# A change to a kernel

A Trainium2 kernel in raw Bass. Each change is traced through the code before it is run; then its result is given, and at the end why.

## The inputs

From the reference program:

~~~python
kernel_name = 'mk_xattn_ffn_d1_seqx_r8_98c636'
~~~

The reference program's inputs, by name, type and shape:

~~~text
x: float32 [4, 256, 128]
ctx_2048: float32 [4, 512, 256]
L0_xattn_Wq: float32 [128, 1024]
L0_xattn_Wkv: float32 [256, 2048]
L0_xattn_null_kv: float32 [2, 64]
L0_xattn_Wout: float32 [1024, 128]
L0_xattn_ln_scale: float32 [128]
L0_xattn_ln_bias: float32 [128]
L0_ffn_ln1_w: float32 [128]
L0_ffn_ln2_w: float32 [128]
L0_ffn_wq: float32 [128, 128]
L0_ffn_wk: float32 [128, 64]
L0_ffn_wv: float32 [128, 64]
L0_ffn_wo: float32 [128, 128]
L0_ffn_router_w: float32 [128, 8]
L0_ffn_w_gate: float32 [8, 128, 448]
L0_ffn_w_up: float32 [8, 128, 448]
L0_ffn_w_down: float32 [8, 448, 128]
~~~

## The kernel

This version passes the check below. Parts that the changes do not touch are left out, as marked.

~~~python
from contextlib import ExitStack
import concourse.bass as bass
from concourse import mybir
F32 = mybir.dt.float32
F32R = mybir.dt.float32r
BF16 = mybir.dt.bfloat16
U32 = mybir.dt.uint32
ALU = mybir.AluOpType
ACT = mybir.ActivationFunctionType
AX_X = mybir.AxisListType.X
P = 128
BANK = 512
B, N, D = 4, 256, 128
TOK = B * N
TT = TOK // P
QT = N // P
M, C = 512, 256
KT = M // P
CT = C // P
# ... lines 20 to 26 stand in the diff
E, HID = 8, 448
PAIRS = E // 2
SLABS = 2 * HID // P
# ... lines 30 to 32 left out
def f(ap):
    return ap.bitcast(F32)
def in_tiles(dram):
    return dram.rearrange("b (t p) d -> p (b t) d", p=P)
class Kernel:
    pass
def token_stats(dve, tiles, src, stats, mean_var, done, aggregated):
    for t in tiles:
        last = dve.bn_stats(stats[:, t, :], src(t))
# ... lines 42 to 44 left out
        last = dve.bn_aggr(mean_var[:, t, :], stats[:, t, :])
    last.then_inc(done, 1)
HP = H // 2
NP = B * HP
# ... lines 49 to 73 left out
        last = act.activation(k.cT_hi[:, i, :], src[:, :], ACT.Copy)
    elif kind == "k":
        last = act.activation(k.keys_hi[:, i, :], src[:, :], ACT.Copy)
    else:
        last = act.activation(values_of(k, i, t, 0), by_head(src[:, :]), ACT.Copy)
# ... lines 79 to 83 left out
        last = dve.tensor_tensor(k.cT_lo[:, i, :], src[:, :], f(k.cT_hi[:, i, :]), ALU.subtract)
    elif kind == "k":
        last = dve.tensor_tensor(k.keys_lo[:, i, :], src[:, :], f(k.keys_hi[:, i, :]), ALU.subtract)
    else:
        last = dve.tensor_tensor(values_of(k, i, t, 1), by_head(src[:, :]), f(values_of(k, i, t, 0)), ALU.subtract)
    last.then_inc(k.first_lo, 1)
def load_and_split(nc, k, dram):
    with ExitStack() as ctx:
        def sb(name, shape, dt=F32):
            return ctx.enter_context(nc.sbuf_tensor(name, shape, dt))
        def sem(name):
            return ctx.enter_context(nc.semaphore(name))
# ... lines 96 to 116 left out
        xn_ready, xnT_ps, xnT_ready, xnT_hi = sem("xn_ready"), sem("xnT_ps"), sem("xnT_ready"), sem("xnT_hi_s")
# ... lines 118 to 120 left out
        block = ctx.enter_context(nc.Block())
# ... lines 122 to 125 left out
        def _(sp):
            sp.dma_start(k.x[:, :, :], in_tiles(dram["x"])).then_inc(x_in, 16)
            sp.dma_start(k.ident[:, :], dram["identity"]).then_inc(const_in, 16)
            sp.dma_start(k.ctx_raw[:, :, :], dram["ctx_2048"][0, :, :].rearrange("(t p) c -> p t c", p=P)).then_inc(k.ctx_in, 16)
            for cols, done in ((KEY_COLS, wk_in), (VALUE_COLS, wv_in)):
                sp.dma_start(wkv_raw[:, :, cols], dram["L0_xattn_Wkv"][:, cols].rearrange("(c p) n -> p c n", p=P)).then_inc(done, 16)
                if cols is KEY_COLS:
                    sp.dma_start(wq_raw[:, :, :], dram["L0_xattn_Wq"].rearrange("c (h d) -> c h d", h=H)).then_inc(wq_in, 16)
            sp.dma_start(wout_raw[:, :, :], dram["L0_xattn_Wout"].rearrange("(p r) d -> r p d", r=P)).then_inc(wout_in, 16)
# ... lines 135 to 164 left out
        def _(pool):
            pool.memset(k.one[:, :], 1.0)
            pool.memset(k.inv_root[:, :], -0.5)
            pool.memset(nv_diag[:, :, :], 0.0).then_inc(diag_zero, 1)
            pool.wait_ge(x_var, 2)
            pool.tensor_scalar(shifted[:, :], mean_var[:, :, 1], LN_EPS, 1.0, ALU.add, ALU.mult).then_inc(x_shifted, 1)
            pool.wait_ge(x_shifted, 1)
            pool.tensor_tensor(rstd[:, :], shifted[:, :], k.inv_root[:, :].broadcast_to([P, TT]), ALU.pow).then_inc(x_rstd, 1)
            pool.wait_ge(wq_hi_s, 1)
            pool.tensor_tensor(k.wq_lo[:, :, :], wq_raw[:, :, :], f(k.wq_hi[:, :, :]), ALU.subtract)
            pool.wait_ge(wout_hi_s, 1)
            pool.tensor_tensor(k.wout_lo[:, :, :], wout_raw[:, :, :], f(k.wout_hi[:, :, :]), ALU.subtract)
# ... lines 177 to 216 left out
        def _(pe):
            def unit(n):
                _, out = first(n)
# ... lines 220 to 266 left out
        last = pe.transpose(out[:, t * P:(t + 1) * P], k.yT[:, b % 2, t * P:(t + 1) * P], k.ident[:, :])
# ... lines 268 to 271 left out
        last = pe.transpose(out[:, t * P:(t + 1) * P], k.h_rms[:, t, :], k.ident[:, :])
# ... lines 273 to 290 left out
def copy_qkv(act, k, b, src):
# ... lines 292 to 296 left out
    act.activation(k.qk[:, :, :, :], tokens[:, :, 0:FH + KV, :], ACT.Copy)
    act.activation(raw_values(k, b), tokens[:, :, FH + KV:, :], ACT.Copy).then_inc(k.qkv_s, 1)
def y_moments(dve, k, b):
    dve.wait_ge(k.y_tok_s, b + 1)
    token_stats(dve, tiles_of(b), lambda t: k.y_tok[:, t % QT, :], k.stats_y, k.mv_y, k.y_var, 2 * b + 2)
def add_residual(dve, k, b):
    for t in tiles_of(b):
        last = dve.scalar_tensor_tensor(k.y_tok[:, t % QT, :], k.y_tok[:, t % QT, :], k.mv_y[:, t, 0:1], k.scale_row[:, :],
                                        ALU.subtract, ALU.mult)
# ... lines 306 to 311 stand in the diff
    last.then_inc(k.x1_s, 1)
def x1_moments(dve, k, b):
# ... lines 314 to 320 left out
        last = dve.tensor_scalar(k.h_rms[:, t % QT, :], k.x1[:, t, :], k.mv_x[:, t, 0:1], k.to_h[:, t:t + 1], ALU.subtract, ALU.mult)
# ... lines 322 to 328 left out
    ins.then_inc(k.dve_step, 1)
    dve.wait_ge(k.dve_step, k.dve_steps)
# ... lines 331 to 336 stand in the diff
        last = engine.tensor_tensor(out[:, :, :, a:a + HD // 2], src[:, :, :, c:c + HD // 2],
                                    sin[:, :, :, a:a + HD // 2].broadcast_to([P, QT, n, HD // 2]), ALU.mult)
    link(engine, k, last)
    link(engine, k, engine.tensor_tensor(src, src, cos.broadcast_to([P, QT, n, HD]), ALU.mult))
    engine.tensor_tensor(dst, src, out, ALU.add).then_inc(done, 1)
def rotate_queries(dve, k, b):
    rotate(dve, k, b, slice(0, FH), rotated_queries(k, b), linked_dve, k.q_done)
def rotate_keys(pool, k, b):
    rotate(pool, k, b, slice(FH, FH + KV), rotated_keys(k, b), linked, k.k_done)
# ... lines 346 to 348 left out
def scale_y(pool, k, b):
    t = slice(b * QT, (b + 1) * QT)
    pool.wait_ge(k.y_var, 2 * b + 2)
    inverse_root(pool, k, k.rstd_y[:, t], k.mv_y[:, t, 1], RMS_EPS).then_inc(k.y_rstd, 1)
def scale_x1(pool, k, b):
    t = slice(b * QT, (b + 1) * QT)
    pool.wait_ge(k.x1_var, 2 * b + 2)
    linked(pool, k, inverse_root(pool, k, k.rstd_x[:, t], k.mv_x[:, t, 1], LN_EPS))
    linked(pool, k, pool.tensor_tensor(k.square[:, t], k.rstd_x[:, t], k.rstd_x[:, t], ALU.mult))
    linked(pool, k, pool.tensor_tensor(k.var_z[:, t], k.square[:, t], k.mv_x[:, t, 1], ALU.mult))
def scale_h(pool, k, b):
    t = slice(b * QT, (b + 1) * QT)
    linked(pool, k, inverse_root(pool, k, k.rms_z[:, t], k.var_z[:, t], RMS_EPS))
    pool.tensor_tensor(k.to_h[:, t], k.rms_z[:, t], k.rstd_x[:, t], ALU.mult).then_inc(k.to_h_s, 1)
def split_hT(pool, k, b):
    pool.wait_ge(k.hT_s, b + 1)
    if b:
# ... lines 366 to 396 stand in the diff
            sem(n) for n in ("p_exp", "e0_s", "total_s", "rinv_s", "p0_s", "p_norm_s"))
        t_ps, t_hi_s, t_lo_s = sem("t_ps"), sem("t_hi_s"), sem("t_lo_s")
        o_ps, o_raw_s, o_sum_s, o_hi_s, o_lo_s = sem("o_ps"), sem("o_raw_s"), sem("o_sum_s"), sem("o_hi_s"), sem("o_lo_s")
        p0_ps, p0_copied, p0_lo_s, y_ps, y_first = (
            sem(n) for n in ("p0_ps", "p0_copied", "p0_lo_s", "y_ps", "y_first"))
        c_ps, c_hi_s, c_lo_s = sem("c_ps"), sem("c_hi_s"), sem("c_lo_s")
        k_ps, k_hi_s, k_lo_s = sem("k_ps"), sem("k_hi_s"), sem("k_lo_s")
        v_ps, v_raw_s, v_hi_s, v_lo_s = sem("v_ps"), sem("v_raw_s"), sem("v_hi_s"), sem("v_lo_s")
        AHEAD = HP // 2
        QUART = 4
        STEPS = range(-2, NP + 3)
# ... lines 408 to 428 left out
        def rows(i):
            return slice(i * DH, (i + 1) * DH)
        def columns(g):
# ... lines 432 to 437 stand in the diff
            sp.dma_start(k.bias_row[:, :], dram["L0_xattn_ln_bias"].partition_broadcast(P)).then_inc(bias_in, 16)
            at = 0
            for name, heads in (("L0_ffn_wq", FH), ("L0_ffn_wk", KV), ("L0_ffn_wv", KV)):
                sp.dma_start(k.wqkv[:, at:at + heads, :], dram[name].rearrange("c (h d) -> c h d", d=HD)).then_inc(w_in, 16)
                at += heads
            sp.dma_start(k.ln1_col[:, :], dram["L0_ffn_ln1_w"].rearrange("(d o) -> d o", o=1)).then_inc(w_in, 16)
            sp.dma_start(k.scale_row[:, :], dram["L0_xattn_ln_scale"].partition_broadcast(P)).then_inc(tables_in, 16)
            for table, name in ((k.cos, "rope_cos"), (k.sin, "rope_sin")):
                sp.dma_start(table[:, :, :], dram[name].rearrange("(t p) d -> p t d", p=P)).then_inc(tables_in, 16)
            sp.dma_start(k.wo[:, :], dram["L0_ffn_wo"]).then_inc(tables_in, 16)
            sp.dma_start(k.router[:, :], dram["L0_ffn_router_w"]).then_inc(tables_in, 16)
            sp.dma_start(k.ln2_row[:, :], dram["L0_ffn_ln2_w"].partition_broadcast(P)).then_inc(tables_in, 16)
            sp.dma_start(k.iota[:, :], dram["expert_ids"].partition_broadcast(P)).then_inc(tables_in, 16)
            for b in range(1, B):
                if b >= 2:
# ... lines 453 to 458 stand in the diff
                if not 0 <= g < NP:
                    return
# ... lines 461 to 463 left out
                elif g >= 1:
                    pe.wait_ge(q_lo_s, g)
# ... lines 466 to 578 left out
            def finish_batch(s):
                if not any(finishing(s, step) is not None for step in (Y_TURN, H_TURN, QKV)):
                    return
                pe.wait_ge(o_raw_s, min(2 * s, 2 * NP))
# ... lines 583 to 586 left out
                if finishing(s, H_TURN) is not None:
# ... lines 588 to 594 stand in the diff
                scores(s + 1, 1)
# ... lines 596 to 610 left out
                weighted_values(s, 0)
# ... lines 612 to 617 stand in the diff
                if not 0 <= g < NP:
# ... lines 619 to 622 left out
                act.activation(q_hi[:, g % 2, :], unit_bank[:, 0:N], ACT.Copy).then_inc(q_hi_s, 1)
# ... lines 624 to 689 left out
            def y_copy(s):
# ... lines 691 to 693 left out
                act.wait_ge(y_ps, m + 1)
# ... lines 695 to 701 stand in the diff
                exponential(s + 1, 0, 0)
# ... lines 703 to 721 left out
                context_head(s, 0)
# ... lines 723 to 728 stand in the diff
                if not 0 <= g < NP:
                    return
                dve.wait_ge(q_hi_s, g + 1)
                if g >= 2:
                    dve.wait_ge(s_ps, 4 * (g - 1))
                dve.tensor_tensor(q_lo[:, g % 2, :], unit_bank[:, 0:N], f(q_hi[:, g % 2, :]), ALU.subtract).then_inc(q_lo_s, 1)
# ... lines 735 to 792 left out
            def finish_early(s):
                if finishing(s, X1_MOMENTS) is not None:
                    dve.wait_ge(o_sum_s, min(2 * s - 2, 2 * NP))
                    x1_moments(dve, k, finishing(s, X1_MOMENTS))
            def y_add(s):
# ... lines 798 to 800 left out
                y = k.yT[:, m // 2 % 2, :]
# ... lines 802 to 808 stand in the diff
                maximum(s + 1, 1, 0)
# ... lines 810 to 825 left out
                maximum(s + 2, 0, 1)
# ... lines 827 to 832 stand in the diff
                if not 0 <= g < NP:
# ... lines 834 to 898 left out
            pool.wait_ge(bias_in, 16)
            pool.tensor_tensor(k.x1[:, :, :], k.x1[:, :, :], over_tiles(k.bias_row), ALU.add).then_inc(k.x_bias_s, 1)
            pool.wait_ge(w_in, 4 * 16)
            linked(pool, k, pool.tensor_tensor(k.wqkv[:, :, :], k.wqkv[:, :, :],
                                               k.ln1_col[:, :].unsqueeze(2).broadcast_to([P, FH + 2 * KV, HD]), ALU.mult))
# ... lines 904 to 910 stand in the diff
                normalise(s, 0, 1)
# ... lines 912 to 917 left out
                whole_sum(s + 1, 0)
# ... lines 919 to 924 stand in the diff
    def sem(name):
        return ctx.enter_context(nc.semaphore(name))
# ... lines 927 to 948 stand in the diff
        HELD = 4
        LANE = P // HELD
        oT = sb("oT", [P, 2, REP * N])
        M_OUT = QT * REP * HELD
        ao_sum, rinv = sb("ao_sum", [P, 2, M_OUT, HD]), sb("rinv4", [P, 2, M_OUT])
        s_pair = [bank(f"s_pair{i}", (P, REP, BANK)) for i in range(2)]
# ... lines 955 to 970 stand in the diff
            return (s // KV + 1, FEATURE_STEPS.index(s % KV)) if 0 <= s < SA - KV and s % KV in FEATURE_STEPS else None
# ... lines 972 to 991 left out
        def query_slot(b, a):
            return q_quad[:, b % 2, :, :, a, :].rearrange("p t h d -> p (t h) d")
        def query_heads(b):
# ... lines 995 to 1007 stand in the diff
                pool.wait_ge(k.k_done, b + 1)
                for a in (0, 1):
                    last = pool.tensor_scalar(key_slot(b, a), key_heads(b), 1.0, 1.0, ALU.mult, ALU.mult)
                linked(pool, k, last)
                for a in (2, 3):
                    last = pool.tensor_tensor(key_slot(b, a), key_heads(b), f(key_slot(b, 0)), ALU.subtract)
# ... lines 1014 to 1020 stand in the diff
                linked(pool, k, pool.tensor_scalar(head, raw, 1.0, 1.0, ALU.mult, ALU.mult))
                pool.tensor_tensor(tail, raw, f(head), ALU.subtract).then_inc(v_s, 1)
            def attention_out(h):
                pool.wait_ge(sum_s, h + 1)
                heads = slice(h % 2 * FH // 2, (h % 2 + 1) * FH // 2)
                for t in range(QT):
                    m = slice(t * REP * HELD, (t + 1) * REP * HELD)
                    last = pool.tensor_tensor(k.ao[:, h // 2 * QT + t, heads, :].rearrange("p (q j) d -> p j q d", j=REP),
                                              ao_sum[:, h % 2, m, :].rearrange("p (j q) d -> p j q d", j=REP),
                                              rinv[:, h % 2, m].rearrange("p (j q) -> p j q", j=REP).unsqueeze(3)
                                              .broadcast_to([P, REP, HELD, HD]), ALU.mult)
                last.then_inc(ao_s, 1)
            def query_quads(b):
# ... lines 1034 to 1040 stand in the diff
                linked(pool, k, last)
                for a in (1, 3):
                    last = pool.tensor_tensor(query_slot(b, a), q_scaled[:, :, :], f(query_slot(b, 0)), ALU.subtract)
                last.then_inc(q_quad_s, 1)
# ... lines 1045 to 1080 stand in the diff
                kind, which = holders[turn - 2]
                if kind == "probs":
# ... lines 1083 to 1085 left out
                elif kind == "features":
                    b, u = which
                    pe.wait_ge(qT_s if u < 2 else kT_s, 2 * b + u % 2 + 1)
# ... lines 1089 to 1098 left out
            def features(b, u, out):
                src = q_quad if u < 2 else k_quad
                pe.wait_ge(q_quad_s if u < 2 else k_quad_s, b + 1)
                for i in range(2):
                    g = 2 * (u % 2) + i
                    for t in range(QT):
                        last = pe.transpose(out[:, i * N + t * P:i * N + (t + 1) * P],
                                            f(src[:, b % 2, t, 4 * g:4 * g + 4, :, :]).rearrange("p h a d -> p (h a d)"),
                                            k.ident[:, :])
                last.then_inc(f_ps, 1)
            def scores(G):
# ... lines 1110 to 1112 left out
                if p == 0:
                    pe.wait_ge(qT_s, 2 * b + 2)
# ... lines 1115 to 1128 stand in the diff
            def transpose_keys0(G):
                if not 0 <= G < SA:
                    return
                out = free_bank("probs", G)
                pe.wait_ge(p_exp, G + 1)
# ... lines 1134 to 1145 left out
            def tokens_first(h):
                out = free_bank("tokens", h)
                pe.wait_ge(zero_s, 1)
                pe.wait_ge(o_s, HELD * (h + 1))
# ... lines 1150 to 1153 left out
                last.then_inc(tok_ps, 1)
            def weighted_values(G):
# ... lines 1156 to 1162 stand in the diff
                for i, x in enumerate((pT_hi, pT_lo)):
                    pe.matmul(o_bank[0:VW, :], v_all[:, b * QT, p, :], x[:, G % 2, 0:KEYS0], start=i == 0, stop=False)
                for i, x in enumerate((pT_hi, pT_lo)):
                    last = pe.matmul(keys1(o_bank[0:VW, :]), v_all[:, b * QT + 1, p, :], x[:, G % 2, KEYS0:],
# ... lines 1167 to 1196 stand in the diff
                    return
                act.wait_ge(max_s, G + 1)
                if G >= 4:
                    act.wait_ge(b_ps, G - 3)
                for j in range(REP):
                    for t in range(QT):
                        n, h = (t + 1) * P, REP * (G % KV) + j
                        last = act.activation(p_raw[:, G % 4, j, t, 0:n], s_bank[(G % 2) * REP + j][:, t * N:t * N + n], ACT.Exp,
                                              bias=neg_max[:, t, h:h + 1])
                last.then_inc(p_exp, 1)
            def probs_head(G):
# ... lines 1208 to 1214 left out
                act.activation(pT_hi[:, G % 2, KEYS0:], b_bank[:, 0:KEYS1], ACT.Copy).then_inc(b_hi_s, 1)
            def output_copy(G):
                if not 0 <= G < SA or G % 2:
                    return
                act.wait_ge(o_ps, G + 1)
                act.wait_ge(zero_s, 1)
                if G // HELD >= 2:
# ... lines 1222 to 1254 stand in the diff
                    return
                dve.wait_ge(s_ps, G + 1)
# ... lines 1257 to 1274 left out
            def output_copy(G):
# ... lines 1276 to 1279 left out
                if G // HELD >= 2:
                    dve.wait_ge(tok_ps, G // HELD - 1)
                dve.tensor_copy(lane(G), o_bank[0:VW, :]).then_inc(o_s, 1)
            def attention_sums(h):
                dve.wait_ge(tok_ps, h + 1)
                if h >= 2:
                    dve.wait_ge(ao_s, h - 1)
                out = a_of("tokens", h)[:, :].rearrange("p (m c) -> p m c", c=LANE)
# ... lines 1288 to 1318 stand in the diff
                         start=first and t == 0, stop=not first and t == 3)
    return last
def route(nc, k, dram):
    with ExitStack() as ctx:
        sb, sem, bank = stage_helpers(nc, ctx)
# ... lines 1324 to 1334 left out
        aoT_ps, aoT_s, att_ps, x2_s, sq_s, mean_s, rrms_s, h2_s, h2T_ps, h2T_s, h2T_hi_s, logit_ps, shifted_s, exp_s, step = (
            sem(f"{n}5") for n in ("aoT_ps", "aoT_s", "att_ps", "x2_s", "sq_s", "mean_s", "rrms_s", "h2_s", "h2T_ps", "h2T_s",
                                   "h2T_hi_s", "logit_ps", "shifted_s", "exp_s", "step"))
        block = ctx.enter_context(nc.Block())
# ... lines 1339 to 1341 left out
        def _(pe):
# ... lines 1343 to 1366 left out
        def _(act):
# ... lines 1368 to 1385 left out
        def _(pool):
            for i in range(2):
                t = slice(4 * i, 4 * i + 4)
                pool.wait_ge(sq_s, i + 1)
                pool.tensor_scalar(mean_sq[:, t], sum_sq[:, t], 1.0 / D, RMS_EPS, ALU.mult, ALU.add).then_inc(mean_s, 1)
                pool.wait_ge(mean_s, i + 1)
                pool.tensor_tensor(rrms[:, t], mean_sq[:, t], k.inv_root[:, :].broadcast_to([P, TT // 2]), ALU.pow).then_inc(rrms_s, 1)
            for i in range(2):
                cols = slice(i * BANK, (i + 1) * BANK)
                pool.wait_ge(h2T_hi_s, i + 1)
                pool.tensor_tensor(k.h2T_lo[:, cols], h2T[:, cols], f(k.h2T_hi[:, cols]), ALU.subtract)
        @block.vector
        def _(dve):
# ... lines 1399 to 1442 left out
    for which, name in enumerate(("L0_ffn_w_gate", "L0_ffn_w_up")):
# ... lines 1444 to 1446 left out
def split_pair(pool, k, g):
    pool.wait_ge(k.raw_in, (g + 1) * 48)
    gu_raw = k.gu_raw[:, :, :, :].rearrange("p a e m -> p a (e m)")
    pool.tensor_tensor(k.dn_hi[:, g, :, :], k.dn_raw[:, :, :], k.one[:, :].unsqueeze(2).broadcast_to([P, SLABS, D]), ALU.mult)
    pool.tensor_scalar(k.gu_hi[:, g, :, :], gu_raw, 1.0, 1.0, ALU.mult, ALU.mult).then_inc(k.hi_made, 1)
    pool.wait_ge(k.hi_made, g + 1)
    pool.tensor_tensor(k.gu_lo[:, g, :, :], gu_raw, f(k.gu_hi[:, g, :, :]), ALU.subtract)
    pool.tensor_tensor(k.dn_lo[:, g, :, :], k.dn_raw[:, :, :], f(k.dn_hi[:, g, :, :]), ALU.subtract).then_inc(k.split_s, 1)
def experts(nc, k, dram, out):
    with ExitStack() as ctx:
        sb, sem, bank = stage_helpers(nc, ctx)
# ... lines 1458 to 1476 left out
        block = ctx.enter_context(nc.Block())
# ... lines 1478 to 1483 left out
        def _(sp):
            for c in range(CH):
                sp.wait_ge(res_s[c], 1)
                sp.dma_start(in_tiles(out)[:, 4 * c:4 * c + 4, :], res[:, 4 * c:4 * c + 4, :]).then_inc(out_s, 16)
            sp.wait_ge(out_s, CH * 16)
# ... lines 1489 to 1565 left out
        def _(dve):
# ... lines 1567 to 1604 left out
def build(nc, dram, out):
    k = Kernel()
    with ExitStack() as ctx:
        def sb(name, shape, dt=F32):
            return ctx.enter_context(nc.sbuf_tensor(name, shape, dt))
        k.x, k.ident = sb("x", [P, TT, D]), sb("ident", [P, P])
# ... lines 1611 to 1617 left out
        k.early = sb("early_tokens", [P, B - 1, QT * (FH + 2 * KV) * HD])
        k.wqkv_hi, k.wqkv_lo = (sb(f"wqkv_{s}", [P, (FH + 2 * KV) * HD], F32R) for s in ("hi", "lo"))
        k.y_tok, k.h_rms, k.hT = sb("y_tok", [P, QT, D]), sb("h_rms", [P, QT, D]), sb("hT", [P, N])
        k.hT_hi, k.hT_lo = (sb(f"hT_{s}", [P, N], F32R) for s in ("hi", "lo"))
        k.qk, k.turned = (sb(n, [P, QT, FH + KV, HD]) for n in ("qk", "turned"))
        k.stats_y, k.stats_x, k.mv_y, k.mv_x = (sb(n, [P, TT, w]) for n, w in (("stats_y", 6), ("stats_x", 6), ("mv_y", 2), ("mv_x", 2)))
# ... lines 1624 to 1626 left out
        (k.y_whole, k.x_bias_s, k.y_tok_ps, k.y_tok_s, k.y_var, k.y_rstd, k.x1_s, k.x1_var, k.pool_step, k.dve_step,
         k.to_h_s, k.h_s, k.hT_ps, k.hT_s, k.hT_lo_s, k.qkv_ps, k.qkv_s, k.q_done, k.k_done) = (
# ... lines 1629 to 1658 stand in the diff
        route(nc, k, dram)
        experts(nc, k, dram, out)
# ... lines 1661 to 1672 left out
def kernel(**inputs):
# ... lines 1674 to 1678 left out
    dram = {name: nc.dram_tensor(f"in_{name}", a.shape, mybir.dt.from_np(a.dtype), kind="ExternalInput").ap()
# ... lines 1680 to 1684 left out
~~~

## The check

Each version is built for the chip and then run in the instruction-level simulator with its race detector on. The run must end, and the outputs must be finite and agree with the reference within bounds. A version can fail by a data race, a semaphore race, a deadlock, NaN or inf, wrong values, a read of memory that it has not written, or a refusal by the build. The simulator fills memory that was never written with NaN and refuses most reads of bytes that still belong to an earlier tile. The race detector takes semaphore waits and drains, with what follows from them, as order. Queue order serves between TensorE's matmuls and transposes, except in the row-tile case below; on another engine it does not order a compute instruction's write after an earlier compute instruction's read, whatever the distance. It also counts as data races, when nothing orders them, two engines on one PSUM bank and 32-partition quadrant, reads included; two matmuls from different row tiles of one tiling mode into one bank and quadrant; and two Pool instructions in which different Q7 cores both read or both write the same 16 partitions, the cores being counted from each operand's start partition. A wait on an engine's compute instruction covers its earlier compute instructions. Most reads of SBUF or PSUM bytes last written under another tensor's name are refused, padding included.

## Change 1, to the kernel above

~~~diff
--- before.py
+++ after.py
@@ -20,7 +20,7 @@
 H, DH = 16, 64
 INNER = H * DH
 X_SCALE = DH ** -0.5
-PROJ = 5
+O_KEPT = 6
 FH, KV, HD = 16, 8, 8
 REP = FH // KV
 F_SCALE = float(HD) ** -0.5
@@ -306,6 +306,7 @@
     linked_dve(dve, k, last)
     dve.wait_ge(k.y_rstd, b + 1)
     dve.wait_ge(k.x_bias_s, 1)
+    dve.wait_ge(k.tables_in, 7 * 16)
     for t in tiles_of(b):
         last = dve.scalar_tensor_tensor(k.x1[:, t, :], k.y_tok[:, t % QT, :], k.rstd_y[:, t:t + 1], k.x1[:, t, :],
                                         ALU.mult, ALU.add)
@@ -331,6 +332,7 @@
 def rotate(engine, k, b, heads, dst, link, done):
     n = heads.stop - heads.start
     engine.wait_ge(k.qkv_s, b + 1)
+    engine.wait_ge(k.tables_in, 7 * 16)
     src, out = k.qk[:, :, heads, :], k.turned[:, :, heads, :]
     sin, cos = k.sin[:, :, :].unsqueeze(2), k.cos[:, :, :].unsqueeze(2)
     for a, c in ((0, HD // 2), (HD // 2, 0)):
@@ -366,31 +368,30 @@
         pool.wait_ge(k.qkv_ps, b)
     linked(pool, k, pool.tensor_scalar(k.hT_hi[:, :], k.hT[:, :], 1.0, 1.0, ALU.mult, ALU.mult))
     pool.tensor_tensor(k.hT_lo[:, :], k.hT[:, :], f(k.hT_hi[:, :]), ALU.subtract).then_inc(k.hT_lo_s, 1)
-def cross_attention(nc, k, dram):
-    with ExitStack() as ctx:
+def attention(nc, k, dram, own, kept):
+    with ExitStack() as ctx, ExitStack() as stage, ExitStack() as room:
         def sb(name, shape, dt=F32):
-            return ctx.enter_context(nc.sbuf_tensor(name, shape, dt))
+            return room.enter_context(nc.sbuf_tensor(name, shape, dt))
         def sem(name):
             return ctx.enter_context(nc.semaphore(name))
         def bank(name):
-            return ctx.enter_context(nc.psum_tensor(name, [P, BANK], F32))
-        O_KEPT = 6
+            return room.enter_context(nc.psum_tensor(name, [P, BANK], F32))
         q_hi, q_lo = (sb(f"q_{s}", [P, 2, N], F32R) for s in ("hi", "lo"))
-        neg_max, bias, d0, e0, row_sum, total, rinv = (
-            sb(n, [P, QT, H]) for n in ("neg_max", "bias", "d0", "e0", "row_sum", "total", "rinv"))
-        p0 = sb("p0", [P, TT, H])
-        p0T = sb("p0T", [H, N])
-        p0T_hi, p0T_lo = (sb(f"p0T_{s}", [H, N], F32R) for s in ("hi", "lo"))
         probs = sb("attn_probs", [P, 2, 2, QT, M])
         pT_hi, pT_lo = (sb(f"pT_{s}", [P, 2, KT, N], F32R) for s in ("hi", "lo"))
         o_raw = sb("o_raw", [P, 2, 2, N])
         o_sum = sb("o_sum", [P, 2, N])
-        o_hi, o_lo = (sb(f"o_{s}", [P, O_KEPT, N], F32R) for s in ("hi", "lo"))
-        v_raw = sb("v_raw", [P, 2, BANK])
+        o_hi, o_lo = k.o_hi, k.o_lo
+        neg_max, bias, d0, e0, row_sum, total, rinv = k.neg_max, k.bias, k.d0, k.e0, k.row_sum, k.total, k.rinv
+        p0 = k.p0
+        p0T = sb("p0T", [H, N])
+        p0T_hi, p0T_lo = (sb(f"p0T_{s}", [H, N], F32R) for s in ("hi", "lo"))
+        v_raw = k.v_raw
         banks = [bank(f"bank{i}") for i in range(8)]
         s_bank, t_bank, unit_bank, out_bank = banks[0:4], banks[4:6], banks[6], banks[7]
         o_part, y_part = out_bank[:, 0:N], out_bank[:, N:2 * N]
-        bias_in, w_in, tables_in = sem("bias_in"), sem("w_in"), sem("tables_in")
+        bias_in, w_in = sem("bias_in"), sem("w_in")
+        tables_in = k.tables_in
         q_ps, q_hi_s, q_lo_s = sem("q_ps"), sem("q_hi_s"), sem("q_lo_s")
         s_ps, max_s, bias_s, d0_s = (sem(n) for n in ("s_ps", "max_s", "bias_s", "d0_s"))
         p_exp, e0_s, total_s, rinv_s, p0_s, p_norm_s = (
@@ -432,6 +433,13 @@
             return slice(2 * (g % HP), 2 * (g % HP) + 2)
         def token_tile(G):
             return G // (2 * HP) * QT + G % QT
+        room.close()
+        own.close()
+        S = self_attention(nc, k, dram, ctx, stage, kept)
+        S.units_done = (k_ps, NP - AHEAD), (v_ps, NP - AHEAD), (v_lo_s, NP - AHEAD)
+        S.queries_done, S.scored, S.exps_done = (q_lo_s, NP), (p_exp, 4 * NP), (t_lo_s, 4 * NP)
+        S.weighted = o_ps, 2 * NP
+        S.unit_bank = unit_bank
         block = ctx.enter_context(nc.Block())
         @block.sync
         def _(sp):
@@ -453,6 +461,7 @@
                     sp.wait_ge(c_ps, (b - 1) * CT)
                 sp.dma_start(k.ctx_raw[:, :, :], dram["ctx_2048"][b, :, :].rearrange("(t p) c -> p t c", p=P)).then_inc(k.ctx_in, 16)
             sp.wait_ge(tables_in, 7 * 16)
+            S.sync(sp)
         @block.tensor
         def _(pe):
             def project_q(g):
@@ -588,7 +597,11 @@
                     turn_h(pe, k, finishing(s, H_TURN), y_part)
                 if finishing(s, QKV) is not None:
                     project_qkv(pe, k, finishing(s, QKV), out_bank)
+            later = S.tensor(pe)
             for s in STEPS:
+                if s == NP + 2:
+                    later.step(-1)
+                    later.step(0)
                 transpose_probs(s - 1, 1, 1)
                 if not after_context(s):
                     keys_unit(s)
@@ -612,6 +625,12 @@
                 context_unit(s, 0)
                 scores(s + 2, 0)
                 context_unit(s, 1)
+                if NP - 3 <= s < NP + 1:
+                    later.first_features(s - NP + 3)
+                if NP <= s + 0 < NP + 2 and s > NP - 1:
+                    later.step(s - NP - 3)
+            for s in range(1, later.END):
+                later.step(s)
         @block.scalar
         def _(act):
             def q_head(g):
@@ -695,7 +714,11 @@
                 if m >= 4:
                     act.wait_ge(k.y_tok_ps, m // 2 - 1)
                 act.activation(k.yT[:, m // 2 % 2, :], y_part, ACT.Copy).then_inc(y_first, 1)
+            later = S.scalar(act)
             for s in STEPS:
+                if s == NP + 2:
+                    later.step(-1)
+                    later.step(0)
                 probs_head(s - 1, 1, 1)
                 if not after_context(s):
                     keys_head(s)
@@ -723,6 +746,14 @@
                 exponential(s + 1, 1, 1)
                 o_copy(s, 0)
                 context_head(s, 1)
+                if s == NP - 3:
+                    later.constants()
+                if NP - 3 <= s < NP - 1:
+                    later.first_features(s - NP + 3)
+                if NP <= s < NP + 2:
+                    later.step(s - NP - 3)
+            for s in range(1, later.END):
+                later.step(s)
         @block.vector
         def _(dve):
             def q_tail(g):
@@ -802,7 +833,11 @@
                 dve.wait_ge(y_ps, m + 1)
                 dve.wait_ge(y_first, m // 2 + 1)
                 dve.tensor_tensor(y, y_part, y, ALU.add).then_inc(k.y_whole, 1)
+            later = S.vector(dve)
             for s in STEPS:
+                if s == NP + 2:
+                    later.step(-1)
+                    later.step(0)
                 probs_tail(s - 1, 1, 1)
                 if not after_context(s):
                     keys_tail(s)
@@ -827,6 +862,12 @@
                 inverse_sum(s + 1, 1)
                 shift(s + 2, 0)
                 context_tail(s, 1)
+                if NP - 1 <= s < NP + 1:
+                    later.first_features(s - NP + 3)
+                if NP <= s < NP + 2:
+                    later.step(s - NP - 3)
+            for s in range(1, later.END):
+                later.step(s)
         @block.gpsimd
         def _(pool):
             def null_gap(g, t):
@@ -904,7 +945,13 @@
             wqkv = k.wqkv[:, :, :].rearrange("p h d -> p (h d)")
             linked(pool, k, pool.tensor_scalar(k.wqkv_hi[:, :], wqkv, 1.0, 1.0, ALU.mult, ALU.mult))
             pool.tensor_tensor(k.wqkv_lo[:, :], wqkv, f(k.wqkv_hi[:, :]), ALU.subtract)
+            later = S.gpsimd(pool)
             for s in STEPS:
+                if s == NP - 3:
+                    later.quads(0)
+                if s == NP + 1:
+                    later.quads(1)
+                    later.first_values()
                 whole_sum(s, 1)
                 normalise(s, 1, 0)
                 normalise(s, 1, 1)
@@ -919,6 +966,7 @@
                 null_gap(s + 1, 1)
                 values_split(s)
                 normalise(s + 1, 0, 0)
+            later.rest()
 def stage_helpers(nc, ctx):
     def sb(name, shape, dt=F32):
         return ctx.enter_context(nc.sbuf_tensor(name, shape, dt))
@@ -927,22 +975,36 @@
     def bank(name, shape=(P, BANK)):
         return ctx.enter_context(nc.psum_tensor(name, list(shape), F32))
     return sb, sem, bank
-def self_attention(nc, k, dram):
-    with ExitStack() as ctx:
-        sb, sem, bank = stage_helpers(nc, ctx)
+def self_attention(nc, k, dram, ctx, stage, kept):
+    def sb(name, shape, dt=F32):
+        return stage.enter_context(nc.sbuf_tensor(name, shape, dt))
+    def sem(name):
+        return ctx.enter_context(nc.semaphore(name))
+    def bank(name, shape=(P, BANK)):
+        return stage.enter_context(nc.psum_tensor(name, list(shape), F32))
+    def keep(name, shape, dt=F32):
+        return kept.enter_context(nc.sbuf_tensor(name, shape, dt))
+    if True:
+        S = Kernel()
         STACK = 4 * HD
         GROUPS = FH * STACK // P
         VW = 2 * HD + 1
         SA = B * KV
+        k.z = keep("z", [P, TT, D])
+        k.ao = keep("ao", [P, TT, FH, HD])
+        keep("spacer", [P, 96])
+        k.gu_raw, k.dn_raw = keep("gu_raw", [P, 2, 2, HID]), keep("dn_raw", [P, SLABS, D])
+        k.gu_hi, k.gu_lo = (keep(f"gu_{n}", [P, PAIRS, 2, 2 * HID], F32R) for n in ("hi", "lo"))
+        k.dn_hi, k.dn_lo = (keep(f"dn_{n}", [P, PAIRS, SLABS, D], F32R) for n in ("hi", "lo"))
         q_quad = sb("q_quad", [P, 2, QT, FH, 4, HD], F32R)
         k_quad = sb("k_quad", [P, 2, QT, FH, 4, HD], F32R)
-        v_all = sb("v_all", [P, TT, KV, VW], F32R)
-        qT, kT = sb("qT_all", [P, GROUPS, TOK], F32R), sb("kT_all", [P, GROUPS, TOK], F32R)
+        qT, kT = sb("qT_all", [P, GROUPS, 2, N], F32R), sb("kT_all", [P, GROUPS, 2, N], F32R)
         mask_f, mask = sb("mask_f", [P, 2 * P]), sb("mask", [P, 2 * P], BF16)
         ident_b = sb("ident_b", [P, P], BF16)
         k.late = sb("late_tokens", [P, 1, QT * (FH + 2 * KV) * HD])
         q_scaled = sb("q_scaled", [P, QT * FH, HD])
         neg_max = sb("neg_max4", [P, QT, FH])
+        v_all = sb("v_all", [P, TT, KV, VW], F32R)
         p_raw = sb("p_raw4", [P, 4, REP, QT, N])
         KEYS0, KEYS1 = REP * N, REP * P
         pT_hi, pT_lo = sb("pT_hi4", [P, 2, KEYS0 + KEYS1], F32R), sb("pT_lo4", [P, 2, KEYS0 + KEYS1], F32R)
@@ -955,16 +1017,16 @@
         s_bank = [s[:, j, :] for s in s_pair for j in range(REP)]
         a_bank, b_bank, o_bank = [bank(f"a_bank{i}") for i in range(2)], bank("b_bank"), bank("o_bank4")
         mask_in, consts_s, zero_s = sem("mask_in"), sem("consts_s"), sem("zero_s")
-        q_hi_s, q_quad_s, k_quad_s, f_ps, qT_s, kT_s, v_s = (
-            sem(f"{n}4") for n in ("q_hi_s", "q_quad_s", "k_quad_s", "f_ps", "qT_s", "kT_s", "v_s"))
+        q_quad_s, k_quad_s, f_ps, qT_s, kT_s, v_s = (
+            sem(f"{n}4") for n in ("q_quad_s", "k_quad_s", "f_ps", "qT_s", "kT_s", "v_s"))
         s_ps, max_s, p_exp, a_ps, b_ps, a_hi_s, b_hi_s, a_lo_s, b_lo_s, o_ps, o_s, tok_ps, sum_s, ao_s = (
             sem(f"{n}4") for n in ("s_ps", "max_s", "p_exp", "a_ps", "b_ps", "a_hi_s", "b_hi_s", "a_lo_s", "b_lo_s", "o_ps", "o_s",
                                    "tok_ps", "sum_s", "ao_s"))
-        block = ctx.enter_context(nc.Block())
         STEPS = range(-3, SA + 3)
         FEATURE_STEPS = (0, 1, 3, 4)
         LATE_BATCH = B - 1
-        POST_STEPS = {-3: "y", 5: "h", 7: "qkv"}
+        Y_STEP, H_STEP, QKV_STEP = 1, 6, 8
+        POST_STEPS = {Y_STEP: "y", H_STEP: "h", QKV_STEP: "qkv"}
         def tokens_at(s):
             return (s - 6) // HELD if s >= 6 and s % HELD == 2 else None
         def features_at(s):
@@ -995,13 +1057,14 @@
             return rotated_queries(k, b).rearrange("p t h d -> p (t h) d")
         def lane(G):
             return oT[LANE * (G % HELD):LANE * (G % HELD) + VW, G // HELD % 2, :]
-        @block.sync
-        def _(sp):
+        def sync(sp):
+            for done in S.units_done:
+                sp.wait_ge(*done)
             sp.dma_start(mask_f[:, :], dram["causal"]).then_inc(mask_in, 16)
+            sp.wait_ge(k.y_whole, B)
             for g in range(PAIRS):
                 fetch_pair(sp, k, dram, g)
-        @block.gpsimd
-        def _(pool):
+        def gpsimd(pool):
             def key_quads(b):
                 if b >= 2:
                     pool.wait_ge(f_ps, (b - 1) * 4)
@@ -1014,7 +1077,7 @@
                 last.then_inc(k_quad_s, 1)
             def values(first, last_batch):
                 n = last_batch - first
-                tok = k.early if n > 1 else k.late
+                tok = k.early[:, first:last_batch, :] if last_batch < B else k.late[:, :, :]
                 raw = tok[:, :, QT * (FH + KV) * HD:].rearrange("p b (t d) -> p b t d", d=HD)
                 dst = v_all[:, first * QT:last_batch * QT, :, :].rearrange("p (b t) h c -> p b (t h) c", b=n)
                 head, tail = dst[:, :, :, 0:HD], dst[:, :, :, HD:2 * HD]
@@ -1034,7 +1097,8 @@
                 if b >= 2:
                     pool.wait_ge(f_ps, (b - 1) * 4)
                 pool.wait_ge(k.q_done, b + 1)
-                pool.wait_ge(q_quad_s, b)
+                if b >= 1:
+                    pool.wait_ge(q_quad_s, b)
                 pool.tensor_scalar(q_scaled[:, :, :], query_heads(b), F_SCALE, 1.0, ALU.mult, ALU.mult)
                 for a in (0, 2):
                     last = pool.tensor_scalar(query_slot(b, a), query_heads(b), F_SCALE, 1.0, ALU.mult, ALU.mult)
@@ -1045,36 +1109,43 @@
             def z(tiles):
                 for t in tiles:
                     pool.tensor_scalar(k.z[:, t, :], k.x1[:, t, :], k.mv_x[:, t, 0:1], k.rstd_x[:, t:t + 1], ALU.subtract, ALU.mult)
-            key_quads(0)
-            scale_y(pool, k, LATE_BATCH)
-            query_quads(1)
-            key_quads(1)
-            pool.memset(oT[:, :, :], 0.0).then_inc(zero_s, 1)
-            pool.memset(f(v_all[:, :, :, 2 * HD]), 1.0)
-            values(0, LATE_BATCH)
-            scale_x1(pool, k, LATE_BATCH)
-            scale_h(pool, k, LATE_BATCH)
-            query_quads(2)
-            key_quads(2)
-            split_hT(pool, k, LATE_BATCH)
-            attention_out(0)
-            rotate_keys(pool, k, LATE_BATCH)
-            values(LATE_BATCH, B)
-            query_quads(3)
-            key_quads(3)
-            attention_out(1)
-            split_pair(pool, k, 0)
-            attention_out(2)
-            split_pair(pool, k, 1)
-            attention_out(3)
-            z(range(TT))
-            split_pair(pool, k, 2)
-            attention_out(4)
-            split_pair(pool, k, 3)
-            for h in range(5, SA // HELD):
-                attention_out(h)
-        @block.tensor
-        def _(pe):
+            def quads(b):
+                if b == 0:
+                    for done in S.units_done:
+                        pool.wait_ge(*done)
+                query_quads(b)
+                key_quads(b)
+            def first_values():
+                pool.wait_ge(*S.weighted)
+                pool.memset(oT[:, :, :], 0.0).then_inc(zero_s, 1)
+                pool.memset(f(v_all[:, :, :, 2 * HD]), 1.0)
+                values(0, 2)
+            def rest():
+                values(2, LATE_BATCH)
+                scale_y(pool, k, LATE_BATCH)
+                quads(2)
+                scale_x1(pool, k, LATE_BATCH)
+                scale_h(pool, k, LATE_BATCH)
+                split_hT(pool, k, LATE_BATCH)
+                attention_out(0)
+                rotate_keys(pool, k, LATE_BATCH)
+                values(LATE_BATCH, B)
+                quads(3)
+                attention_out(1)
+                split_pair(pool, k, 0)
+                attention_out(2)
+                split_pair(pool, k, 1)
+                attention_out(3)
+                z(range(TT))
+                split_pair(pool, k, 2)
+                attention_out(4)
+                split_pair(pool, k, 3)
+                for h in range(5, SA // HELD):
+                    attention_out(h)
+            later = Kernel()
+            later.quads, later.first_values, later.rest = quads, first_values, rest
+            return later
+        def tensor(pe):
             def bank_read(turn):
                 if turn < 2:
                     return
@@ -1115,14 +1186,15 @@
                     pe.wait_ge(kT_s, 2 * b + 2)
                 if G == 0:
                     pe.wait_ge(consts_s, 2)
+                    pe.wait_ge(*S.scored)
                 if G >= 2:
                     pe.wait_ge(p_exp, G - 1)
                 for j in range(REP):
                     r = STACK * ((REP * p + j) % 4)
                     out = s_bank[(G % 2) * REP + j]
                     for t in range(QT):
-                        pe.matmul(out[:, t * N:(t + 1) * N], qT[r:r + STACK, p // 2, b * N + t * P:b * N + (t + 1) * P],
-                                  kT[r:r + STACK, p // 2, b * N:(b + 1) * N], start=t == 0, stop=False)
+                        pe.matmul(out[:, t * N:(t + 1) * N], qT[r:r + STACK, p // 2, b % 2, t * P:(t + 1) * P],
+                                  kT[r:r + STACK, p // 2, b % 2, :], start=t == 0, stop=False)
                 for j in range(REP):
                     last = pe.matmul(diagonal(s_bank[(G % 2) * REP + j]), ident_b[:, :], mask[:, :], start=False, stop=True)
                 last.then_inc(s_ps, 1)
@@ -1156,7 +1228,9 @@
                 if not 0 <= G < SA:
                     return
                 b, p = divmod(G, KV)
-                pe.wait_ge(v_s, 1 + (b == LATE_BATCH))
+                pe.wait_ge(v_s, max(b, 1))
+                if G == 0:
+                    pe.wait_ge(k.y_whole, B)
                 pe.wait_ge(b_lo_s, G + 1)
                 if G >= 1:
                     pe.wait_ge(o_s, G)
@@ -1167,30 +1241,35 @@
                                      start=False, stop=i == 1)
                 last.then_inc(o_ps, 1)
             def extra(s):
-                if s == -3:
+                if s == Y_STEP:
                     turn_y(pe, k, LATE_BATCH, free_bank("y", LATE_BATCH))
-                if s == 5:
+                if s == H_STEP:
                     turn_h(pe, k, LATE_BATCH, free_bank("h", LATE_BATCH))
-                if s == 7:
+                if s == QKV_STEP:
                     project_qkv(pe, k, LATE_BATCH, free_bank("qkv", LATE_BATCH))
                 if features_at(s) is not None:
                     features(*features_at(s), free_bank("features", features_at(s)))
                 if tokens_at(s) is not None:
                     tokens_first(tokens_at(s))
-            for s in STEPS:
+            def first_features(u):
+                if u == 0:
+                    pe.wait_ge(*S.queries_done)
+                else:
+                    pe.wait_ge(*((qT_s, u) if u <= 2 else (kT_s, 1)))
+                features(0, u, S.unit_bank)
+            def step(s):
                 transpose_keys0(s)
                 extra(s)
-                if s == -3:
-                    for u in range(4):
-                        features(0, u, s_bank[u])
                 transpose_keys1(s)
                 weighted_values(s - 1)
                 scores(s + 3)
-        @block.scalar
-        def _(act):
+            later = Kernel()
+            later.first_features, later.step, later.END = first_features, step, STEPS.stop
+            return later
+        def scalar(act):
             def queries_first(b, u, src):
                 act.wait_ge(f_ps, 4 * b + u + 1)
-                act.activation(qT[:, 2 * u:2 * u + 2, b * N:(b + 1) * N], src[:, :].rearrange("p (g n) -> p g n", g=2), ACT.Copy)\
+                act.activation(qT[:, 2 * u:2 * u + 2, b % 2, :], src[:, :].rearrange("p (g n) -> p g n", g=2), ACT.Copy)\
                     .then_inc(qT_s, 1)
             def exponentials(G):
                 if not 0 <= G < SA:
@@ -1222,33 +1301,32 @@
                     act.wait_ge(tok_ps, G // HELD - 1)
                 act.activation(lane(G), o_bank[0:VW, :], ACT.Copy).then_inc(o_s, 1)
             def extra(s):
-                if s == -3:
+                if s == Y_STEP:
                     copy_y(act, k, LATE_BATCH, a_of("y", LATE_BATCH))
-                if s == 5:
+                if s == H_STEP:
                     copy_hT(act, k, LATE_BATCH, a_of("h", LATE_BATCH))
-                if s == 7:
+                if s == QKV_STEP:
                     copy_qkv(act, k, LATE_BATCH, a_of("qkv", LATE_BATCH))
                 if features_at(s) is not None and features_at(s)[1] < 2:
                     queries_first(*features_at(s), a_of("features", features_at(s)))
-            for a in (0, 2):
-                last = act.activation(query_slot(0, a), query_heads(0), ACT.Copy, scale=F_SCALE)
-            last.then_inc(q_hi_s, 1)
-            for s in STEPS:
+            def constants():
+                act.wait_ge(mask_in, 16)
+                act.activation(mask[:, :], mask_f[:, :], ACT.Copy).then_inc(consts_s, 1)
+                act.activation(ident_b[:, :], k.ident[:, :], ACT.Copy).then_inc(consts_s, 1)
+            def first_features(u):
+                queries_first(0, u, S.unit_bank)
+            def step(s):
                 probs_head(s)
                 extra(s)
-                if s == -3:
-                    for u in range(2):
-                        queries_first(0, u, s_bank[u])
-                    act.wait_ge(mask_in, 16)
-                    act.activation(mask[:, :], mask_f[:, :], ACT.Copy).then_inc(consts_s, 1)
-                    act.activation(ident_b[:, :], k.ident[:, :], ACT.Copy).then_inc(consts_s, 1)
                 exponentials(s + 2)
                 output_copy(s - 1)
-        @block.vector
-        def _(dve):
+            later = Kernel()
+            later.constants, later.first_features, later.step, later.END = constants, first_features, step, STEPS.stop
+            return later
+        def vector(dve):
             def keys_first(b, u, src):
                 dve.wait_ge(f_ps, 4 * b + u + 1)
-                dve.tensor_copy(kT[:, 2 * (u - 2):2 * (u - 2) + 2, b * N:(b + 1) * N], src[:, :].rearrange("p (g n) -> p g n", g=2))\
+                dve.tensor_copy(kT[:, 2 * (u - 2):2 * (u - 2) + 2, b % 2, :], src[:, :].rearrange("p (g n) -> p g n", g=2))\
                     .then_inc(kT_s, 1)
             def maxima(G):
                 if not 0 <= G < SA:
@@ -1288,31 +1366,32 @@
                 dve.tensor_reduce(ao_sum[:, h % 2, :, :], out[:, :, 0:2 * HD].rearrange("p m (a d) -> p m d a", a=2), AX_X, ALU.add)
                 dve.reciprocal(rinv[:, h % 2, :], out[:, :, 2 * HD]).then_inc(sum_s, 1)
             def extra(s):
-                if s == 0:
+                if s == Y_STEP + 1:
+                    y_moments(dve, k, LATE_BATCH)
+                if s == Y_STEP + 2:
                     add_residual(dve, k, LATE_BATCH)
                     x1_moments(dve, k, LATE_BATCH)
-                if s == 3:
+                if s == H_STEP - 1:
                     make_h(dve, k, LATE_BATCH)
-                if s == 9:
+                if s == QKV_STEP + 2:
                     rotate_queries(dve, k, LATE_BATCH)
                 if features_at(s) is not None and features_at(s)[1] >= 2:
                     keys_first(*features_at(s), a_of("features", features_at(s)))
                 if tokens_at(s) is not None:
                     attention_sums(tokens_at(s))
-            dve.wait_ge(q_hi_s, 1)
-            for a in (1, 3):
-                last = dve.scalar_tensor_tensor(query_slot(0, a), query_heads(0), F_SCALE, f(query_slot(0, 0)), ALU.mult, ALU.subtract)
-            last.then_inc(q_quad_s, 1)
-            for s in STEPS:
-                if s == -3:
-                    y_moments(dve, k, LATE_BATCH)
-                    for u in range(2, 4):
-                        keys_first(0, u, s_bank[u])
+            def first_features(u):
+                keys_first(0, u, S.unit_bank)
+            def step(s):
                 maxima(s + 2)
                 probs_tail(s)
                 extra(s)
                 probs_tail_1(s)
                 output_copy(s - 1)
+            later = Kernel()
+            later.first_features, later.step, later.END = first_features, step, STEPS.stop
+            return later
+        S.sync, S.gpsimd, S.tensor, S.scalar, S.vector = sync, gpsimd, tensor, scalar, vector
+        return S
 def residual(pe, k, c, x, first):
     for t in range(4):
         last = pe.matmul(k.d_bank[c][:, t * P:(t + 1) * P], x[:, 4 * c + t, :], k.ident[:, :],
@@ -1629,30 +1708,30 @@
             ctx.enter_context(nc.semaphore(n)) for n in (
                 "y_whole", "x_bias_s", "y_tok_ps", "y_tok_s", "y_var", "y_rstd", "x1_s", "x1_var", "pool_step", "dve_step",
                 "to_h_s", "h_s", "hT_ps", "hT_s", "hT_lo_s", "qkv_ps", "qkv_s", "q_done", "k_done"))
-        with ExitStack() as own:
-            def sw(name, shape, dt=F32R):
-                return own.enter_context(nc.sbuf_tensor(name, shape, dt))
-            k.wq_hi, k.wq_lo = (sw(f"wq_{s}", [P, H, DH]) for s in ("hi", "lo"))
-            k.wkv_hi, k.wkv_lo = (sw(f"wkv_{s}", [P, CT, 2 * INNER]) for s in ("hi", "lo"))
-            k.wout_hi, k.wout_lo = (sw(f"wout_{s}", [P, HP, D]) for s in ("hi", "lo"))
-            k.xnT_hi, k.xnT_lo = (sw(f"xnT_{s}", [P, TOK]) for s in ("hi", "lo"))
-            k.u_hi, k.u_lo = (sw(f"u_{s}", [H, D]) for s in ("hi", "lo"))
-            k.s0n = sw("s0n", [P, TT, H], F32)
-            k.ctx_raw = sw("ctx_raw", [P, KT, C], F32)
-            k.cT_hi, k.cT_lo = (sw(f"cT_{s}", [P, CT, M]) for s in ("hi", "lo"))
-            k.keys_hi, k.keys_lo = (sw(f"keys_{s}", [P, HP, M]) for s in ("hi", "lo"))
-            k.vals = sw("vals", [P, KT, H, 2 * DH])
-            k.ctx_in, k.first_ps, k.first_hi, k.first_lo = (
-                own.enter_context(nc.semaphore(n)) for n in ("ctx_in", "first_ps", "first_hi", "first_lo"))
-            load_and_split(nc, k, dram)
-            cross_attention(nc, k, dram)
-        k.z = sb("z", [P, TT, D])
-        k.ao = sb("ao", [P, TT, FH, HD])
-        k.gu_raw, k.dn_raw = sb("gu_raw", [P, 2, 2, HID]), sb("dn_raw", [P, SLABS, D])
-        k.gu_hi, k.gu_lo = (sb(f"gu_{s}", [P, PAIRS, 2, 2 * HID], F32R) for s in ("hi", "lo"))
-        k.dn_hi, k.dn_lo = (sb(f"dn_{s}", [P, PAIRS, SLABS, D], F32R) for s in ("hi", "lo"))
-        k.raw_in, k.hi_made, k.split_s = (ctx.enter_context(nc.semaphore(n)) for n in ("raw_in", "hi_made", "split_s"))
-        self_attention(nc, k, dram)
+        k.raw_in, k.hi_made, k.split_s, k.tables_in = (
+            ctx.enter_context(nc.semaphore(n)) for n in ("raw_in", "hi_made", "split_s", "tables_in"))
+        own = ExitStack()
+        def sw(name, shape, dt=F32R):
+            return own.enter_context(nc.sbuf_tensor(name, shape, dt))
+        k.vals = sw("vals", [P, KT, H, 2 * DH])
+        k.wout_hi, k.wout_lo = (sw(f"wout_{s}", [P, HP, D]) for s in ("hi", "lo"))
+        k.u_hi, k.u_lo = (sw(f"u_{s}", [H, D]) for s in ("hi", "lo"))
+        k.s0n = sw("s0n", [P, TT, H], F32)
+        k.keys_hi, k.keys_lo = (sw(f"keys_{s}", [P, HP, M]) for s in ("hi", "lo"))
+        k.xnT_hi, k.xnT_lo = (sw(f"xnT_{s}", [P, TOK]) for s in ("hi", "lo"))
+        k.wq_hi, k.wq_lo = (sw(f"wq_{s}", [P, H, DH]) for s in ("hi", "lo"))
+        k.o_hi, k.o_lo = (sw(f"o_{s}", [P, O_KEPT, N]) for s in ("hi", "lo"))
+        k.neg_max, k.bias, k.d0, k.e0, k.row_sum, k.total, k.rinv = (
+            sw(n, [P, QT, H], F32) for n in ("neg_max", "bias", "d0", "e0", "row_sum", "total", "rinv"))
+        k.p0 = sw("p0", [P, TT, H], F32)
+        k.ctx_raw = sw("ctx_raw", [P, KT, C], F32)
+        k.cT_hi, k.cT_lo = (sw(f"cT_{s}", [P, CT, M]) for s in ("hi", "lo"))
+        k.wkv_hi, k.wkv_lo = (sw(f"wkv_{s}", [P, CT, 2 * INNER]) for s in ("hi", "lo"))
+        k.v_raw = sw("v_raw", [P, 2, BANK], F32)
+        k.ctx_in, k.first_ps, k.first_hi, k.first_lo = (
+            ctx.enter_context(nc.semaphore(n)) for n in ("ctx_in", "first_ps", "first_hi", "first_lo"))
+        load_and_split(nc, k, dram)
+        attention(nc, k, dram, own, ctx)
         k.d_bank = [ctx.enter_context(nc.psum_tensor(f"d_bank{c}", [P, BANK], F32)) for c in range(CH)]
         k.x2, k.weights = sb("x2", [P, TT, D]), sb("weights", [P, TT, E])
         k.h2T_hi, k.h2T_lo = sb("h2T_hi", [P, TOK], F32R), sb("h2T_lo", [P, TOK], F32R)
~~~

### Trace

1. The hunks, in order.
- `PROJ` goes, `O_KEPT = 6` becomes global.
- `add_residual` and `rotate` gain `wait_ge(k.tables_in, 7 * 16)`.
- `cross_attention` becomes `attention`; its tensors and banks live in `room`; `o_hi`, `o_lo`, the softmax statistics, `p0`, `v_raw` move to `own`.
- `room.close()` and `own.close()` run before the block; `self_attention` allocates over those bytes; gates `units_done`, `queries_done`, `scored`, `exps_done`, `weighted` are defined.
- SP calls `S.sync(sp)` last.
- PE, ACT and DVE interleave `later.first_features` and `later.step(-3..0)` into the cross loop; Pool adds `quads(0)`, `quads(1)`, `first_values()`, `rest()`.
- `self_attention` keeps `z`, `ao`, `spacer`, `gu_*`, `dn_*`; `qT`, `kT` become `[P, GROUPS, 2, N]`; `v_all` moves; `q_hi_s4` goes.
- Late-batch steps move to 1, 6, 8.
- `sync` waits on `units_done` and `y_whole`.
- `values` selects `tok` by batch; the Pool order changes.
- `scores(0)` waits on `S.scored`; `weighted_values` waits on `v_s >= max(b, 1)` and `y_whole`.
- Batch 0 features go through `S.unit_bank`.
- `build` reorders `own`.

2. Constants: TT = 8, QT = 2, HP = 8, NP = 32, AHEAD = 4, SA = 32, STACK = 32, GROUPS = 4. The cross loop runs s = -2..34.

3. New names. `PROJ` has no printed use. `self_attention` returns `S` before the gate attributes are set, and the closures read them only inside the block, after assignment. `S.exps_done` is defined and read in no printed line.

4. `tables_in`: SP issues scale_row, cos, sin, wo, router, ln2_row, iota: 7 DMAs, 112, equal to the full count. In `add_residual` the read of `k.scale_row` stands before the new wait. That read was already there for batches 0 to 2, so it is not a new access; line 897 and earlier are partly left out.

5. `v_s` counts. `values(0, 2)` gives 1, `values(2, 3)` gives 2, `values(3, 4)` gives 3. The waits are b=0: 1, b=1: 1, b=2: 2, b=3: 3. They match. `tok` is `early[:, 0:2]`, `early[:, 2:3]`, then `late` since 4 < 4 is false; n is 2, 1, 1, fitting `b=n`. Is `early[:, 2]` written before `values(2, 3)`? Pool's `rotate_keys` for batch 2 waits `qkv_s >= 3`, provided it stands in the cross loop; that schedule is left out.

6. Step schedule. `later.step(s - NP - 3)` gives -3 at s=32 and -2 at s=33; -1 and 0 come at s=34; then 1..34. All of -3..34 run once on PE, ACT and DVE. First features: PE u=0..3 at s=29..32, ACT u=0,1 at s=29,30, DVE u=2,3 at s=31,32. On PE, u=1 waits `qT_s >= 1`, u=2 `qT_s >= 2`, u=3 `kT_s >= 1`, each the reader of the previous turn in `unit_bank`. u=0 waits `q_lo_s >= 32`. `units_done` reaches PE through `q_quad_s`, since `quads(0)` waits on it first. The bank chain closes.

7. `q_quad_s`: formerly DVE gave increment 1; now Pool's `query_quads(0)` does. Four calls give 1..4 against `b + 1`. Consistent.

8. `qT`, `kT` slot reuse. Batch b+1 is written to slot (b+1)%2 at steps 8b + {0,1,3,4}, after `f_ps`. Slot (b+1)%2 was last read by `scores` of batch b-1, G up to 8b-1, issued at step 8b-4. The transposes follow those matmuls on PE, and a wait on an engine's compute instruction covers its earlier compute instructions. The write after read is ordered. Batch 3: features at steps 16..20 need `quads(3)`, which needs `q_done >= 4` from DVE step 10. No cycle.

9. PSUM aliasing. The Trainium skill, "PSUM — Partial Sum Buffer", gives 8 banks per partition. Both stages hold 8. If allocation repeats in order, new `s_bank[0..3]` lie on old `s_bank`, `a_bank` on `t_bank`, `b_bank` on `unit_bank`, `o_bank4` on `out_bank`.
- `scores(0)` waits `p_exp >= 128`, all cross exponentials, which covers ACT. DVE's maxima precede those exponentials through the bias chain.
- `transpose_keys0(0)` at s=34 writes `a_bank[0]`; `bank_read(0)` returns with no wait. The last reader of `t_bank` is DVE's `probs_tail(31, 1, 1)`, at its s=32, signalled by `t_lo_s = 128`. The printed code never waits on `exps_done`. Transitively: the transpose waits `p_exp4 >= 1`, the exponential waits `max_s4 >= 1`, and `maxima(0)` is DVE step -2 at the end of s=33, after `probs_tail(31, 1, 1)`. ACT's `probs_head` precedes the exponential on ACT. This closes.
- `b_bank` on `unit_bank`: `keys_first(0, 3)` precedes `maxima(0)` on DVE and is covered the same way.
- `o_bank4` on `out_bank`: `weighted_values(0)` at step 1 waits `y_whole >= 4`, which covers the `y_part` readers. `finish_batch(34)` and the copies for batch 2's `H_TURN` and `QKV` in `out_bank` depend on constants that are left out.

10. SBUF aliasing, bytes per partition from the base of `own`. Old: vals 0-32768, wout to 40960, u to 41984, s0n to 42496, keys to 75264, xnT to 83456, wq to 91648, o_hi/o_lo to 103936, seven statistics to 104832, p0 to 105344, ctx_raw to 109440, cT to 117632, wkv to 150400, v_raw to 154496, q to 158592, probs to 174976, pT to 191360. New: z 4096, ao to 8192, spacer to 8576, gu_raw to 15744, dn_raw to 19328, gu to 76672, dn to 105344, q_quad to 113536, k_quad to 121728, qT to 129920, kT to 138112, masks to 139904, late to 141952, q_scaled to 142976, neg_max4 to 143104, v_all to 147456, p_raw4 to 163840, pT4 to 176128. The kept part ends at exactly 105344, where `ctx_raw` begins, so the spacer aligns the early writes with ctx_raw, cT and wkv.

11. Early writes against old readers.
- q_quad, k_quad, qT, kT, masks, q_scaled, neg_max4, v_all lie on ctx_raw, cT, wkv. Their last readers are the key and value matmuls, counted by `k_ps`, `v_ps` at 28, which Pool and SP both wait for. 28 is batches 1 to 3 (24) plus 4, plausible with AHEAD; the increments are left out.
- p_raw4 lies on wkv, v_raw, q_hi/lo and the first 5248 bytes of probs. Slot 0 is 147456-151552 (wkv, v_raw), written at ACT step -2, behind `s_ps4`, hence behind `units_done`. Slot 1 reaches 155648 (q_hi), written at ACT step -1, behind `s_ps4`, hence behind the cross scores on PE that read q_hi. Slot 2 reaches 159744, into probs, at step 0, s=34, after a `scores(2)` that follows the last probs transposes on PE. Ordered.
- pT_hi4 lies on probs and is written from step 0 behind PE; ordered likewise.
- oT starts at 176128, inside old pT_hi; its memset follows `wait_ge(*S.weighted)`. The `pT_lo` reading of `pT_hi` by DVE precedes those matmuls.
- gu_raw, dn_raw lie on vals; SP waits `y_whole >= 4`, after all weighted values. gu/dn splits follow `raw_in`, so they follow `y_whole` too.

12. Deadlock. Pool blocks at the start of s=33 on `o_ps >= 64`; PE's last weighted values at s=32 need normalisation of group 31, done by Pool at s=31. Pool's `quads(0)` at s=29 needs `v_lo_s >= 28` from its own earlier `values_split`. Whether `y_whole` counts one per batch is unprinted; `y_first, m // 2 + 1` suggests so.

13. Weighing. No printed line shows a certain fault. The riskiest new access is `transpose_keys0(0)` into the old `t_bank` without `exps_done`, closed by `pe.wait_ge(p_exp, G + 1)` with `act.wait_ge(max_s, G + 1)`. The remaining risk is a race on aliased bytes or `out_bank` under lines left out. The forecast is a narrow pass.

Verdict before the run: it passes the check (chance of passing: 52 in 100).

### Result

The version failed with a data race.

~~~text
RaceCondition: Single-core race (core 0)
READ(mv_y) without proper synchronization with prior op WRITE(mv_y) which is DVE instruction #635, but this READ is only synchronized with DVE instructions through #634.
Prior Instruction I-7155 : DVE BNStatsAggregate wait:S[y_var]>=7 out=[dt.float32@mv_y_set+12:[[16, 128], [1, 2]]] in=[dt.float32@stats_y_set+36:[[48, 128], [1, 6]]] 
Current Instruction I-7168 : DVE TensorScalarPtr out=[dt.float32@y_tok_set:[[256, 128], [1, 128]]] in=[dt.float32@y_tok_set:[[256, 128], [1, 128]], dt.float32@mv_y_set+12:[[16, 128], [1, 1]], dt.float32@scale_row_set:[[128, 128], [1, 128]]] op0=AluOpType.subtract reverse0=False op1=AluOpType.mult reverse1=False apply_transpose=False is_tensor_scalar_addr=False is_scalar_tensor_tensor=True is_tensor_tensor_scan=False negate_second_output=False 
~~~

## Trying a fix

The message names an element offset of 12 in `mv_y`, which is tile 6, the first tile of batch 3. The prior operation is the aggregate in `y_moments`, with the wait `y_var>=7`. The current one is the first `scalar_tensor_tensor` of `add_residual`. Counting two statistics before the two aggregates, #634 likely makes y_var 7, #635 is the aggregate, and the next makes it 8. `add_residual` waits for nothing on `y_var` before its read. The old code had steps -3 and 0 between the pair; the change puts them at `Y_STEP + 1` and `Y_STEP + 2`. At step 3 `maxima(5)` reaches, through `scores(5)`, `p_exp >= 4` and `max_s`, only `maxima(3)` of step 1, before the aggregate. The repair has to supply the aggregates' completion, which is `y_var >= 2 * b + 2`. Inside `add_residual` it holds under every schedule. `y_rstd` and `tables_in` are waited for only after the read.

~~~diff
--- before.py
+++ after.py
@@ -301,4 +301,5 @@
     token_stats(dve, tiles_of(b), lambda t: k.y_tok[:, t % QT, :], k.stats_y, k.mv_y, k.y_var, 2 * b + 2)
 def add_residual(dve, k, b):
+    dve.wait_ge(k.y_var, 2 * b + 2)
     for t in tiles_of(b):
         last = dve.scalar_tensor_tensor(k.y_tok[:, t % QT, :], k.y_tok[:, t % QT, :], k.mv_y[:, t, 0:1], k.scale_row[:, :],
~~~

For batch 3 the wait is for 8, which the second aggregate supplies, so both aggregates and the earlier statistics reads of `y_tok` are ordered before the in-place write. The count is the one `scale_y` already uses, and `y_moments` stands earlier in the same queue, so a deadlock is unlikely. The larger risk is a second race that this one hid: a shared buffer of the late batch, or aliased bytes, under waits that are left out. Chance of passing: 64 in 100.

The patched version passed the check.

The pass confirms that an explicit wait on `y_var` closes the race, and the check found no further fault behind it; the patched version was not run on a chip. It cures the fault, and every step of the change stays. Batches 0 to 2 also take the wait, though they raised no race. The order given for #634 rested on left-out lines, as its "likely" says; the patch does not depend on it.

## Why change 1 failed

The rule is the check's: DVE queue order alone does not order a read after an earlier write, so a semaphore wait or a drain must cover the write.

In the original kernel, `y_moments` at step -3 was followed by `keys_first`. `scores(0)` waited `kT_s >= 2` and `maxima(0)` waited `s_ps >= 1`, so DVE had waited on a later DVE instruction before `add_residual` at step 0. In the change, `keys_first(0, 3)` runs before the pair, so that round trip no longer covers the aggregates.

The Trainium skill, "VectorE: DVE Perf Modes", measured stale scalar reads between consecutive DVE ops and says that one intervening op removes them. `output_copy(1)` and `maxima(5)` intervene, so the checker is stricter than that page and likely only the checker objects (chip not run).

The trace in hindsight. Step 1 noted "Late-batch steps move to 1, 6, 8", but of the late-batch calls in DVE's `extra(s)` only step 10 was used later (in step 8); no step walked the early ones, where `y_moments` moved from step -3 to 2 and `add_residual` from 0 to 3.

Step 4 stood on the racing instruction but looked only at `k.scale_row`, closing with "so it is not a new access". It assumed that an unchanged body stays ordered at a new call site. Step 13's "No printed line shows a certain fault" therefore rested on an unvisited place.

The byte totals of step 10 recount correctly. Step 11 omits that the end of `pT_lo4`, bytes 174976 to 176128, lies over the old `pT_hi`. The patched version keeps that overlap, the early `scale_row` read and the missing printed wait on `exps_done`, and it passed.

To carry over. When a change moves calls on the schedule of an engine other than TensorE in raw Bass, check each producer and consumer pair on that engine, where either of them or a call between them moved, for a wait chain or a drain that still covers the write. An unchanged helper may have relied on a round trip through another engine that the move removed.
